# A change to a kernel

A Trainium2 kernel in raw Bass. Each change is traced through the code before it is run; then its result is given, and at the end why.

## The inputs

From the reference program:

~~~python
kernel_name = 'mk_conv_seq_d1_conv_nhwc128_r4_9134ee'
~~~

The reference program's inputs, by name, type and shape:

~~~text
x: float32 [8, 16, 128, 32]
L0_conv_g1: float32 [32]
L0_conv_b1: float32 [32]
L0_conv_qkv_w: float32 [32, 96]
L0_conv_qkv_b: float32 [96]
L0_conv_rpb: float32 [441, 4]
L0_conv_proj_w: float32 [32, 32]
L0_conv_proj_b: float32 [32]
L0_conv_g2: float32 [32]
L0_conv_b2: float32 [32]
L0_conv_fc1_w: float32 [32, 128]
L0_conv_fc1_b: float32 [128]
L0_conv_fc2_w: float32 [128, 32]
L0_conv_fc2_b: float32 [32]
~~~

## The kernel

This version passes the check below. Parts that the changes do not touch are left out, as marked.

~~~python
from contextlib import ExitStack
import concourse.bass as bass
from concourse import mybir
B, H, W, C = 8, 16, 128, 32
HEADS, HD = 4, 8
WH, WW, SHIFT = 4, 32, 2
TOK = WH * WW
GW = W // WW
NG = H // WH
WPI = GW * NG
F = 4 * C
IMG = WPI * C
SCALE = HD ** -0.5
EPS = 1e-5
SLOT_PARTS = ((0, 0, 0, 1, 2, 1), (2, 1, 0, 0, 0, 1))
HIGH, MID, LOW = 0, 1, 2
AUX = 6
NBUF = 3
ROW = GW * 2 * NG * TOK
PAIRS = B * WPI // 2
PPI = WPI // 2
GROUPS = PAIRS // 2
OCTETS = PAIRS // 4
LEAD = 4
AV_LAG = 2
NPROB = 4
_WIDTHS = dict(g1=1, b1=1, qkb=1, qks=1, colscale=128, wqk=128, ident=128, id3=32,
# ... lines 28 to 32 left out
NPCOL = _at
PSPLIT = PCOL["g2"][0]
def swin_kernel(nc, x, params, rel_i_in, rel_j_in, aux_in, scratch, rel_scratch, out):
    fp32, bf16 = mybir.dt.float32, mybir.dt.bfloat16
    ALU, ACT, AX = mybir.AluOpType, mybir.ActivationFunctionType, mybir.AxisListType
    with ExitStack() as ctx:
        def sb(name, shape, dt=fp32):
            return ctx.enter_context(nc.sbuf_tensor(name, shape, dt))
        def sem(name):
            return ctx.enter_context(nc.semaphore(name))
        def two(name):
            return [sem(name + "0"), sem(name + "1")]
        X = sb("X", [128, B * IMG])
        par = sb("par", [128, NPCOL])
        def P(name):
            lo, hi = PCOL[name]
            return par[:, lo:hi]
        rel_i = sb("rel_i", [128, 2, 2, TOK], bf16)
        rel_j = sb("rel_j", [128, GW, 2, 2, TOK], bf16)
# ... lines 52 to 94 left out
        def psum(name, cols):
            return ctx.enter_context(nc.psum_tensor(name, [128, cols], fp32))
        ps1, ps2, pq = psum("ps1", 1024), psum("ps2", 1024), psum("pq", 1024)
        pav, pch = psum("pav", 512), psum("pch", 512)
        Q0, Q1 = pq[:, 0:512], pq[:, 512:1024]
        FC1 = (ps1, pq, ps2)
        def first_home(j):
            return ps2 if j in (1, 3) else ps1
        def mlp_home(m, lo):
            return (pav, pch)[m % 2] if m < B - 1 else (Q1 if lo else Q0)
        d_x = [sem(f"d_x{b}") for b in range(B)]
        d_par, d_reli, d_relj = two("d_par"), sem("d_reli"), sem("d_relj")
# ... lines 107 to 119 left out
                                                   sem("pb_ready"))
        ident_ready, reli_ready = sem("ident_ready"), sem("reli_ready")
        relj_hi, relj_rest, relj_mid, relj_low = sem("relj_hi"), sem("relj_rest"), sem("relj_mid"), sem("relj_low")
        sum_done, mean_done, xc_done, sq_done = two("sum_done"), two("mean_done"), two("xc_done"), two("sq_done")
        vsum_done, var_done, rstd_done, yn_done = two("vsum_done"), two("var_done"), two("rstd_done"), two("yn_done")
        yTp_done = two("yTp_done")
        yT_done, yT2_done, xpb_done, xmb_done = sem("yT_done"), sem("yT2_done"), sem("xpb_done"), sem("xmb_done")
        qk_done, hi_done, rest_done = sem("qk_done"), sem("hi_done"), sem("rest_done")
        mid_done, lo_done, vp_done, va_done = sem("mid_done"), sem("lo_done"), sem("vp_done"), sem("va_done")
        s1_done, max_done, mT_done = sem("s1_done"), sem("max_done"), sem("mT_done")
        mhi_done, mmid_done = sem("mhi_done"), sem("mmid_done")
        s2_done, exp_done, av_done = sem("s2_done"), sem("exp_done"), sem("av_done")
        oT_done, otok_done, rec_done, on_done = sem("oT_done"), sem("otok_done"), sem("rec_done"), sem("on_done")
        onTp_done, onT_done, proj_done, x2_done = (sem("onTp_done"), sem("onT_done"), sem("proj_done"),
                                                   sem("x2_done"))
        fc1_done, gelu_done, fc2_done = sem("fc1_done"), sem("gelu_done"), sem("fc2_done")
        mtok_done, res_done, xT_done = sem("mtok_done"), sem("res_done"), sem("xT_done")
        rel_raw, rel_rest = prob[:, 2, 0:512], prob[:, 3, 0:512]
        block = ctx.enter_context(nc.Block())
        def after(eng, s, count):
            if count > 0:
                eng.wait_ge(s, count)
        def first_norm(n):
            return (1, 0) if n == 1 else (0, max(n - 1, 0))
        def second_norm(m):
            return 1, m + 1
        def img(b):
            return X[:, b * IMG:(b + 1) * IMG]
        def per_window(t):
            return t.rearrange("p (n c) -> p n c", c=C)
        def slot(n, i):
            return i if n == 0 else 1 - i
        def low_parts(n, i):
            return 2 * n + i if n else 1
        def gather_first(eng, part, qk):
            eng.wait_ge(d_scr[part], 16)
            eng.wait_ge((zero_q, zero_k)[qk][0], 1)
            for s in range(6):
                if SLOT_PARTS[qk][s] == part:
                    dst = (q_rows, k_rows)[qk][s:128:8, 0, :].rearrange("p (a n) -> p a n", n=512)
                    src = scratch[0, part].rearrange("u a k e n -> k e (u a) n")[qk]
                    eng.dma_start(dst[:, 4:8], src[:, 4:8]).then_inc(d_first, 16)
        def window_rows(P_, hh, wi):
            at = ((P_ % PPI // 2 * 2 + hh) * NG + 2 * (P_ % 2) + wi) * TOK
            return slice(at, at + TOK)
        def gathered(n):
            return 16 * (13 * (n // NBUF) + (12 if n % NBUF else 0))
        def gather(eng, n, part, qk):
            eng.wait_ge(d_scr[part], 16 * (n + 1))
            if n >= NBUF:
                eng.wait_ge(s2_done, PPI * (n - NBUF + 1))
            else:
                eng.wait_ge((zero_q, zero_k)[qk][n], 1)
            for s in range(6):
                if SLOT_PARTS[qk][s] == part:
                    dst = (q_rows, k_rows)[qk][s:128:8, n % NBUF, :].rearrange("p (a n) -> p a n", n=512)
                    src = scratch[n % 2, part].rearrange("u a k e n -> k e (u a) n")[qk]
                    eng.dma_start(dst, src).then_inc(d_qk[n % NBUF], 16)
        FIRST = -LEAD
        @block.sync
        def _(sp):
            sp.dma_start(img(0), x[:, 0:IMG]).then_inc(d_x[0], 16)
            sp.dma_start(img(1), x[:, IMG:2 * IMG]).then_inc(d_x[1], 16)
            sp.dma_start(par[:, PSPLIT:], params[:, PSPLIT:]).then_inc(d_par[1], 16)
            sp.dma_start(prob[:, 2, 0:512], rel_j_in).then_inc(d_relraw, 16)
            sp.dma_start(img(2), x[:, 2 * IMG:3 * IMG]).then_inc(d_x[2], 16)
            sp.dma_start(prob[:, 0, 0:512], rel_i_in).then_inc(d_reli, 16)
            sp.dma_start(aux_first[:].bitcast(fp32),
                         aux_in.rearrange("k j n -> (k j) n")[:, 0:ROW // 4].rearrange("r (a n) -> a r n", n=256)) \
                .then_inc(d_aux_first, 16)
            def aux_rows(i):
                lo = 0 if i else ROW // 2
                sp.wait_ge(zero_q[i], 1)
                sp.dma_start(q_rows[AUX:128:8, i, lo:].bitcast(fp32), aux_in[0, :, lo // 2:]).then_inc(d_aux[i], 16)
                sp.wait_ge(zero_k[i], 1)
                sp.dma_start(k_rows[AUX:128:8, i, lo:].bitcast(fp32), aux_in[1, :, lo // 2:]).then_inc(d_aux[i], 16)
            for i in range(2):
                aux_rows(i)
            sp.dma_start(img(3), x[:, 3 * IMG:4 * IMG]).then_inc(d_x[3], 16)
            for part in range(3):
                sp.wait_ge((relj_hi, relj_mid, relj_low)[part], 1)
                sp.dma_start(rel_scratch[part].rearrange("j c n -> c j n"), rel_parts[:, part, :]).then_inc(d_relscr, 16)
            def scatter(n, part):
                if n > 2:
                    sp.wait_ge(d_qk[(n - 2) % NBUF], gathered(n - 2))
                if n == 2:
                    sp.wait_ge(d_first, 192)
                sp.wait_ge((hi_done, mid_done, lo_done)[part], low_parts(n, 1) if part == LOW else 2 * n + 2)
                sp.dma_start(scratch[n % 2, part].rearrange("u a k e n -> (a k e) u n"),
                             parts[:, n % 2, part, :, :]).then_inc(d_scr[part], 16)
            def clear_max(n):
                sp.wait_ge(s2_done, PPI * (n - NBUF + 1))
                dst = q_rows[AUX:128:32, n % NBUF, :].bitcast(fp32)
                sp.dma_start(dst, aux_in[0, 0:1, :].to_broadcast([4, ROW // 2])).then_inc(d_qk[n % NBUF], 16)
            def send_max(k):
                b, wx = k // GW, k % GW
                for at, t, done in ((AUX, m_hi, mhi_done), (AUX + 32, m_mid, mmid_done)):
                    sp.wait_ge(done, k + 1)
                    sp.dma_start(q_rows[at:128:64, b % NBUF, wx * 1024:(wx + 1) * 1024],
                                 t[:, k % 2, :]).then_inc(d_m[k % 2], 16)
            def scatter_first(part):
                sp.wait_ge((hi_done, mid_done, lo_done)[part], low_parts(0, 1) if part == LOW else 2)
                sp.dma_start(scratch[0, part, 1].rearrange("a k e n -> (a k e) n"),
                             parts[:, 0, part, 1, :]).then_inc(d_scr[part], 16)
            scatter_first(HIGH)
            sp.wait_ge(d_relscr, 48)
            sp.dma_start(rel_j[0:96].rearrange("p c e h n -> p (c e h n)"),
                         rel_scratch.rearrange("a j c n -> (a j) (c n)")).then_inc(d_relj, 16)
            scatter_first(MID)
            gather_first(sp, HIGH, 0)
            scatter_first(LOW)
            gather_first(sp, HIGH, 1)
            gather_first(sp, LOW, 0)
            gather_first(sp, LOW, 1)
            for p in range(FIRST, PAIRS):
                b, s = p // PPI, p % PPI
                n = b + 2
                if p % 2 == 0 and 0 <= (p + 2) // 2 < GROUPS:
                    send_max((p + 2) // 2)
                if s == 0 and 2 <= b + 1 < B:
                    gather(sp, b + 1, LOW, 0)
                    gather(sp, b + 1, LOW, 1)
                if p == -2:
                    scatter(1, HIGH)
                    scatter(1, MID)
                    gather(sp, 1, HIGH, 0)
                if p == 0:
                    scatter(1, LOW)
                    gather(sp, 1, HIGH, 1)
                    gather(sp, 1, MID, 0)
                    gather(sp, 1, LOW, 0)
                    gather(sp, 1, LOW, 1)
                if p == 3:
                    aux_rows(2)
                if s == (1 if b else 3) and b + 4 < B:
                    sp.dma_start(img(b + 4), x[:, (b + 4) * IMG:(b + 5) * IMG]).then_inc(d_x[b + 4], 16)
                if 2 <= n < B:
                    if s == 3 and n >= NBUF:
                        clear_max(n)
                    if s == 4:
                        scatter(n, HIGH)
                    if s == 5:
                        scatter(n, MID)
                        gather(sp, n, HIGH, 0)
                    if s == 6:
                        scatter(n, LOW)
                        gather(sp, n, HIGH, 1)
                    if s == 7:
                        gather(sp, n, MID, 0)
                        gather(sp, n, MID, 1)
            for m in range(B - 1):
                sp.wait_ge(res_done, m + 1)
                sp.dma_start(out[:, m * IMG:(m + 1) * IMG], res[:, m % 2, :]).then_inc(d_out[m % 2], 16)
            for half in range(2):
                sp.wait_ge(res_done, B + half)
                sp.dma_start(out[:, (B - 1) * IMG + 256 * half:(B - 1) * IMG + 256 * (half + 1)],
                             res[:, 1, 256 * half:256 * (half + 1)]).then_inc(d_out[1], 16)
            sp.wait_ge(d_out[0], 16 * (B // 2))
            sp.wait_ge(d_out[1], 16 * (B // 2 + 1))
        @block.gpsimd
        def _(pool):
            pool.memset(sel[:].rearrange("p k s n -> p (k s n)").bitcast(fp32), 0.0).then_inc(sel_zero, 1)
            pool.memset(q_rows[:, 0, ROW // 2:].bitcast(fp32), 0.0).then_inc(zero_q[0], 1)
            pool.memset(neghalf[:], -0.5).then_inc(half_ready, 1)
            def values_home(i):
                pool.memset(va[:, i], 0.0).then_inc(va_ready, 1)
                pool.wait_ge(va_ready, 2 * i + 1)
                pool.memset(va[:, i, 16:].rearrange("p (n c) -> p n c", c=32)[:, :, HD:HD + 1],
                            1.0).then_inc(va_ready, 1)
            values_home(0)
            pool.wait_ge(half_ready, 1)
            pool.wait_ge(sel_zero, 1)
            pool.wait_ge(d_par[0], 16)
            for qk in range(2):
                lo = PCOL["id3"][0] + 16 * qk
                for part in range(4):
                    at = [i for i in range(7) if (SLOT_PARTS[qk] + (3,))[i] == part]
                    step = at[1] - at[0] if len(at) > 1 else 1
                    dst = sel[:, qk, part, :].rearrange("p (j s) -> p j s", s=8)[:, :, at[0]:at[-1] + 1:step]
                    pool.tensor_copy(dst, par[:, lo:lo + 16].unsqueeze(2).to_broadcast([128, 16, len(at)])) \
                        .then_inc(sel_ready, 1)
            def mean_of(t):
                i, seq = t
                pool.wait_ge(sum_done[i], seq + 1)
                after(pool, xc_done[i], seq)
                pool.tensor_scalar(mean[:, i, :], ssum[:, i, :], 1.0 / C, None, ALU.mult).then_inc(mean_done[i], 1)
            def variance_of(t):
                i, seq = t
                pool.wait_ge(vsum_done[i], seq + 1)
                after(pool, rstd_done[i], seq)
                pool.tensor_scalar(var[:, i, :], vsum[:, i, :], 1.0 / C, EPS, ALU.mult, ALU.add).then_inc(var_done[i], 1)
            def center(t, n):
                i, seq = t
                pool.wait_ge(mean_done[i], seq + 1)
                after(pool, yn_done[i], seq)
                pool.tensor_tensor(per_window(xc[:, i, :]), per_window(img(n)),
                                   mean[:, i, :].unsqueeze(2).to_broadcast([128, WPI, C]),
                                   ALU.subtract).then_inc(xc_done[i], 1)
            def power(t):
                i, seq = t
                pool.wait_ge(var_done[i], seq + 1)
                after(pool, yn_done[i], seq)
                pool.tensor_tensor(rstd[:, i, :], var[:, i, :], neghalf[:], ALU.pow).then_inc(rstd_done[i], 1)
            def scale(t):
                i, seq = t
                pool.wait_ge(rstd_done[i], seq + 1)
                pool.wait_ge(xc_done[i], seq + 1)
                if i == 1 and seq:
                    after(pool, yT2_done, seq - 1)
                else:
                    after(pool, yTp_done[i], seq)
                pool.tensor_tensor(per_window(yn[:, i, :]), per_window(xc[:, i, :]),
                                   rstd[:, i, :].unsqueeze(2).to_broadcast([128, WPI, C]),
                                   ALU.mult).then_inc(yn_done[i], 1)
            def low_part(n, i):
                pool.wait_ge(mid_done, 2 * n + i + 1)
                after(pool, d_scr[LOW], 16 * (n - 1))
                u = slot(n, i)
                pool.tensor_tensor(parts[:, n % 2, LOW, u, :], rest[:, u, :], parts[:, n % 2, MID, u, :],
                                   ALU.subtract).then_inc(lo_done, 1)
            def square(t):
                i, seq = t
                pool.wait_ge(xc_done[i], seq + 1)
                pool.wait_ge(vsum_done[i], seq)
                pool.tensor_tensor(sq[:, i, :], xc[:, i, :], xc[:, i, :], ALU.mult).then_inc(sq_done[i], 1)
            def add_proj_bias(b):
                pool.wait_ge(pb_ready, 1)
                pool.wait_ge(xc_done[first_norm(b)[0]], first_norm(b)[1] + 1)
                pool.tensor_tensor(per_window(img(b)), per_window(img(b)),
                                   pb[:].unsqueeze(1).to_broadcast([128, WPI, C]), ALU.add).then_inc(xpb_done, 1)
            def add_mlp_bias(m):
                pool.wait_ge(xc_done[1], m + 2)
                pool.tensor_tensor(per_window(img(m)), per_window(img(m)),
                                   P("fc2b").unsqueeze(1).to_broadcast([128, WPI, C]), ALU.add).then_inc(xmb_done, 1)
# ... lines 354 to 365 left out
            for p in range(0, PAIRS + 1):
                b, s = p // PPI, p % PPI
                n = b + 2
                if s == 0 and 0 <= b - 2 < B - 2:
# ... lines 370 to 399 left out
        def _(dve):
            dve.memset(zero[:], 0.0).then_inc(zero_ready, 1)
            dve.memset(k_rows[:, 0, ROW // 2:].bitcast(fp32), 0.0).then_inc(zero_k[0], 1)
            def sums(t, n):
                i, seq = t
                after(dve, xc_done[i], seq)
                dve.tensor_reduce(ssum[:, i, :], per_window(img(n)), AX.X, ALU.add).then_inc(sum_done[i], 1)
            def means(t, n):
                i, seq = t
                sums(t, n)
                dve.wait_ge(sum_done[i], seq + 1)
                dve.tensor_scalar(mean[:, i, :], ssum[:, i, :], 1.0 / C, None, ALU.mult).then_inc(mean_done[i], 1)
            def square_sums(t):
                i, seq = t
                dve.wait_ge(sq_done[i], seq + 1)
                after(dve, rstd_done[i], seq)
                dve.tensor_reduce(vsum[:, i, :], per_window(sq[:, i, :]), AX.X, ALU.add).then_inc(vsum_done[i], 1)
            def variances(t):
                i, seq = t
                square_sums(t)
                dve.wait_ge(vsum_done[i], seq + 1)
                dve.tensor_scalar(var[:, i, :], vsum[:, i, :], 1.0 / C, EPS, ALU.mult, ALU.add).then_inc(var_done[i], 1)
            def center(t, n):
                i, seq = t
                dve.wait_ge(mean_done[i], seq + 1)
                after(dve, yn_done[i], seq)
                dve.tensor_tensor(per_window(xc[:, i, :]), per_window(img(n)),
                                  mean[:, i, :].unsqueeze(2).to_broadcast([128, WPI, C]),
                                  ALU.subtract).then_inc(xc_done[i], 1)
            def scale(t):
                i, seq = t
                if i == 1 and seq:
                    after(dve, yT2_done, seq - 1)
                dve.wait_ge(rstd_done[i], seq + 1)
                dve.tensor_tensor(per_window(yn[:, i, :]), per_window(xc[:, i, :]),
                                  rstd[:, i, :].unsqueeze(2).to_broadcast([128, WPI, C]),
                                  ALU.mult).then_inc(yn_done[i], 1)
            def remainder(n, i, src):
                if n > 1:
                    dve.wait_ge(lo_done, low_parts(n - 1, i))
                elif n == 1:
                    dve.wait_ge((lo_done, lo_first)[i], 1)
                dve.wait_ge(hi_done, 2 * n + i + 1)
                u = slot(n, i)
                dve.scalar_tensor_tensor(rest[:, u, :], src, qk_bias[:], parts[:, n % 2, HIGH, u, :],
                                         ALU.add, ALU.subtract).then_inc(rest_done, 1)
            def row_max(j):
                k = j // 2
                if j % 2 == 0:
                    after(dve, mT_done, k - 1)
                dve.wait_ge(s1_done, j + 1)
                dst = negm[:, k % 2].rearrange("p (a g) -> p a g", g=NG)[:, :, 2 * (j % 2):2 * (j % 2) + 2]
                dve.tensor_reduce(dst, first_home(j)[:].rearrange("p (a u n) -> p a u n", u=2, n=TOK), AX.X, ALU.max,
                                  negate=True).then_inc(max_done, 1)
            def middle_max(k):
                dve.wait_ge(mhi_done, k + 1)
                after(dve, d_m[k % 2], 32 * (k // 2))
                dve.tensor_tensor(m_mid[:, k % 2, :], Q1[0:16, 0:TOK], m_hi[:, k % 2, :],
                                  ALU.subtract).then_inc(mmid_done, 1)
            def normalize(q):
                dve.wait_ge(otok_done, q + 1)
                o = pch[:].rearrange("p (n c) -> p n c", c=16)
                after(dve, on_done, q)
                dve.reciprocal(rec[:].unsqueeze(2), o[:, :, HD:HD + 1]).then_inc(rec_done, 1)
                dve.wait_ge(rec_done, q + 1)
                dve.tensor_tensor(onorm[:].rearrange("p (n d) -> p n d", d=HD), o[:, :, 0:HD],
                                  rec[:].unsqueeze(2).to_broadcast([128, 32, HD]), ALU.mult).then_inc(on_done, 1)
            def add_attention(q):
                dve.wait_ge(proj_done, q + 1)
                dve.wait_ge(xpb_done, q // 2 + 1)
                xs = img(q // 2).rearrange("p (g t c) -> p t g c", g=NG, t=GW)[:, 2 * (q % 2):2 * (q % 2) + 2]
                dve.tensor_tensor(xs, xs, pch[:, 0:256].rearrange("p (t g c) -> p t g c", t=2, g=NG),
                                  ALU.add).then_inc(x2_done, 1)
            def mlp_tokens(m, lo=0, hi=512):
                dve.wait_ge(fc2_done, m + 1 + lo // 256)
                after(dve, res_done, m)
                dve.transpose(m_tok[:, lo:hi], mlp_home(m, lo)[:, lo:hi]).then_inc(mtok_done, 1)
            def add_residual(m, lo=0, hi=512):
                dve.wait_ge(mtok_done, m + 1 + lo // 256)
                dve.wait_ge(xmb_done, m + 1)
                after(dve, d_out[m % 2], 16 * (m // 2))
                dve.tensor_tensor(res[:, m % 2, lo:hi], m_tok[:, lo:hi], img(m)[:, lo:hi], ALU.add).then_inc(res_done, 1)
            def channels_second(m):
                i, seq = second_norm(m)
                dve.wait_ge(yn_done[i], seq + 1)
                dve.transpose(yT2[:, m, :], yn[:, i, :]).then_inc(yT2_done, 1)
            def square(t):
                i, seq = t
                dve.wait_ge(xc_done[i], seq + 1)
                after(dve, vsum_done[i], seq)
                dve.tensor_tensor(sq[:, i, :], xc[:, i, :], xc[:, i, :], ALU.mult).then_inc(sq_done[i], 1)
# ... lines 491 to 495 left out
            dve.wait_ge(w_ready, 1)
            dve.tensor_scalar(wqk[:], wqk_c[:], P("g1"), None, ALU.mult).then_inc(w_ready, 1)
            variances(first_norm(0))
            dve.wait_ge(d_x[1], 16)
# ... lines 500 to 509 left out
            dve.tensor_copy(b1wide[:], P("b1").to_broadcast([128, 128])).then_inc(w_ready, 1)
            dve.tensor_scalar(wv[:], P("wv"), P("g1"), None, ALU.mult).then_inc(w_ready, 1)
            dve.tensor_scalar(w1[:], P("w1"), P("g2"), None, ALU.mult).then_inc(w_ready, 1)
            dve.wait_ge(d_x[2], 16)
            means(first_norm(2), 2)
            dve.wait_ge(relj_mid, 1)
            dve.tensor_tensor(rel_parts[:, LOW, :], rel_rest, rel_parts[:, MID, :], ALU.subtract).then_inc(relj_low, 1)
            scale(first_norm(1))
            dve.wait_ge(b_ready, 1)
            remainder(0, 0, pch[:])
            remainder(0, 1, pav[:])
            dve.wait_ge(b_ps, 2)
            dve.tensor_scalar(v_bias[:], Q0[:, 0:128], P("vb"), None, ALU.add).then_inc(b_ready, 1)
            dve.wait_ge(mid_done, 1)
            dve.wait_ge(rest_done, 1)
            dve.tensor_tensor(parts[:, 0, LOW, 0, :], rest[:, 0, :], parts[:, 0, MID, 0, :], ALU.subtract) \
                .then_inc(lo_first, 1)
            dve.tensor_tensor(f_bias[:], Q0[:, 128:129], P("fc1b"), ALU.add).then_inc(b_ready, 1)
            dve.wait_ge(pb_ps, 1)
            dve.tensor_tensor(pb[:], Q0[:, 256:256 + C], P("pb"), ALU.add).then_inc(pb_ready, 1)
            dve.wait_ge(sel_done, 1)
            dve.tensor_copy(k_rows[:, 0, 0:1024], ps2[:]).then_inc(k_first, 1)
            dve.wait_ge(sel_done, 2)
            dve.tensor_copy(k_rows[:, 0, 1024:1536], pch[:]).then_inc(k_first, 1)
            row_max(0)
            row_max(1)
            variances(first_norm(2))
            middle_max(0)
            row_max(2)
            row_max(3)
            remainder(1, 0, pav[:])
            remainder(1, 1, pch[:])
            def copy_oT(q):
                dve.wait_ge(av_done, 4 * q + 4)
                dve.wait_ge(otok_done, q)
                dve.tensor_copy(oT[:], pav[:]).then_inc(oT_done, 1)
            def copy_onT(q):
                dve.wait_ge(onTp_done, q + 1)
                dve.wait_ge(proj_done, q)
                dve.tensor_copy(onT[:], pch[:, 0:256]).then_inc(onT_done, 1)
            for p in range(PAIRS):
                b, s = p // PPI, p % PPI
                n = b + 2
                if p % 4 == 0 and 0 <= (p - 8) // 4 < OCTETS:
                    add_attention((p - 8) // 4)
                if s == 0 and 3 <= b + 3 < B:
                    dve.wait_ge(d_x[b + 3], 16)
                    sums(first_norm(b + 3), b + 3)
                if p % 4 == 2 and 0 <= (p - 6) // 4 < OCTETS:
                    normalize((p - 6) // 4)
                if p >= 0 and n < B and s in (1, 3):
                    remainder(n, s // 2, (Q1, Q0)[s // 2])
                if s == 6 and 0 <= b - 2 < B - 2:
                    channels_second(b - 2)
                if s == 4 and 0 <= b - 1 < B - 2:
                    dve.wait_ge(x2_done, 2 * b)
                    sums(second_norm(b - 1), b - 1)
                if s == 5 and 3 <= b + 3 < B:
                    square_sums(first_norm(b + 3))
                if s == 7 and 0 <= b - 1 < B - 2:
                    square_sums(second_norm(b - 1))
                if s == 7 and b == B - 1:
                    scale(second_norm(b - 1))
                if p % 2 == 0 and 0 <= (p + 2) // 2 < GROUPS:
                    middle_max((p + 2) // 2)
                if 0 <= p < PAIRS - LEAD:
                    row_max(p + LEAD)
                if s == 4 and b == B - 1:
                    dve.wait_ge(x2_done, 2 * b)
                    means(second_norm(b - 1), b - 1)
                    center(second_norm(b - 1), b - 1)
                    square(second_norm(b - 1))
                    variances(second_norm(b - 1))
            add_attention(OCTETS - 2)
            channels_second(B - 2)
            copy_oT(OCTETS - 1)
            normalize(OCTETS - 1)
            copy_onT(OCTETS - 1)
            mlp_tokens(0)
            add_attention(OCTETS - 1)
            dve.wait_ge(x2_done, OCTETS)
            means(second_norm(B - 1), B - 1)
            center(second_norm(B - 1), B - 1)
            add_residual(0)
            mlp_tokens(1)
            variances(second_norm(B - 1))
            add_residual(1)
            for m in range(2, B - 1):
                mlp_tokens(m)
                add_residual(m)
                if m == B - 5:
                    channels_second(B - 1)
                if m == B - 3:
                    dve.wait_ge(xmb_done, B)
                    dve.transpose(xT[:], img(B - 1)).then_inc(xT_done, 1)
            after(dve, d_out[(B - 1) % 2], 16 * ((B - 1) // 2))
            for half in range(2):
                lo, hi = 256 * half, 256 * (half + 1)
                dve.wait_ge(fc2_done, B + half)
                dve.transpose(res[:, (B - 1) % 2, lo:hi], mlp_home(B - 1, lo)[:, lo:hi]).then_inc(res_done, 1)
        @block.scalar
        def _(act):
            def square(t):
                i, seq = t
                act.wait_ge(xc_done[i], seq + 1)
                after(act, vsum_done[i], seq)
                act.activation(sq[:, i, :], xc[:, i, :], ACT.Square).then_inc(sq_done[i], 1)
            def copy_yT(n, src):
                i, seq = first_norm(n)
                act.wait_ge(yTp_done[i], seq + 1)
                after(act, vp_done, n - 1)
                act.activation(yT[:, n % 2, :], src, ACT.Copy).then_inc(yT_done, 1)
            def high_part(n, i, src):
                act.wait_ge(qk_done, n + 1)
                after(act, d_scr[HIGH], 16 * (n - 1))
                act.activation(parts[:, n % 2, HIGH, slot(n, i), :], src, ACT.Identity,
                               bias=qk_bias[:]).then_inc(hi_done, 1)
            def middle_part(n, i):
                act.wait_ge(rest_done, 2 * n + i + 1)
                after(act, d_scr[MID], 16 * (n - 1))
                act.activation(parts[:, n % 2, MID, slot(n, i), :], rest[:, slot(n, i), :], ACT.Copy).then_inc(mid_done, 1)
            def values(n):
                act.wait_ge(vp_done, n + 1)
                after(act, av_done, PPI * (n - 1))
                act.activation(va[:, n % 2, 16:].rearrange("p (n c) -> p n c", c=32)[:, :, 0:HD],
                               Q0.rearrange("p (n c) -> p n c", c=HD), ACT.Copy).then_inc(va_done, 1)
            def high_max(k):
                act.wait_ge(mT_done, k + 1)
                after(act, d_m[k % 2], 32 * (k // 2))
                act.activation(m_hi[:, k % 2, :], Q1[0:16, 0:TOK], ACT.Copy).then_inc(mhi_done, 1)
            def exponential(j):
                act.wait_ge(s2_done, j + 1)
                after(act, av_done, j - NPROB + 1)
                act.activation(prob[:, j % NPROB, :], ps2[:], ACT.Exp).then_inc(exp_done, 1)
            def gelu(m, half):
                act.wait_ge(fc1_done, 2 * m + half + 1)
                after(act, fc2_done, m - 1)
                act.activation(hT[m % 2][:, 1024 * half:1024 * (half + 1)], FC1[(2 * m + half) % 3][:], ACT.Gelu,
                               bias=f_bias[:]).then_inc(gelu_done, 1)
            act.dma_start(par[:, 0:PSPLIT], params[:, 0:PSPLIT]).then_inc(d_par[0], 16)
            act.wait_ge(zero_ready, 1)
            act.activation(k_rows[:, 1, :].bitcast(fp32), zero[:].to_broadcast([128, ROW // 2]),
                           ACT.Copy).then_inc(zero_k[1], 1)
            act.activation(q_rows[:, 1, :].bitcast(fp32), zero[:].to_broadcast([128, ROW // 2]),
                           ACT.Copy).then_inc(zero_q[1], 1)
            square(first_norm(0))
            act.wait_ge(d_par[0], 16)
            act.activation(ident_b[:], P("ident"), ACT.Copy).then_inc(ident_ready, 1)
            square(first_norm(1))
            act.wait_ge(d_par[1], 16)
            act.activation(id3_b[:], P("id3"), ACT.Copy).then_inc(ident_ready, 1)
            act.wait_ge(d_relraw, 16)
            act.activation(rel_parts[:, HIGH, :], rel_raw, ACT.Copy).then_inc(relj_hi, 1)
            copy_yT(0, Q0)
            act.wait_ge(relj_rest, 1)
            act.activation(rel_parts[:, MID, :], rel_rest, ACT.Copy).then_inc(relj_mid, 1)
            act.wait_ge(d_reli, 16)
            act.activation(rel_i[:].rearrange("p e h n -> p (e h n)"), prob[:, 0, 0:512],
                           ACT.Copy).then_inc(reli_ready, 1)
            act.wait_ge(b_ready, 1)
            high_part(0, 0, pch[:])
            high_part(0, 1, pav[:])
            middle_part(0, 0)
            copy_yT(1, Q1)
            middle_part(0, 1)
            act.wait_ge(sel_done, 1)
            act.activation(q_rows[:, 0, 0:1024], ps1[:], ACT.Copy).then_inc(q_first, 1)
            act.wait_ge(sel_done, 2)
            act.activation(k_rows[:, 0, 1536:2048], pav[:], ACT.Copy).then_inc(k_last, 1)
            act.activation(q_rows[:, 0, 1024:2048], pq[:], ACT.Copy).then_inc(q_first, 1)
            square(first_norm(2))
            gather_first(act, MID, 0)
            gather_first(act, MID, 1)
            for p in range(FIRST, PAIRS):
                b, s = p // PPI, p % PPI
                n = b + 2
                if p >= 0 and n < B:
                    if s == 0:
                        copy_yT(n, Q0)
                    if s == 1:
                        high_part(n, 0, Q1)
                    if s == 2:
                        high_part(n, 1, Q0)
                if p % 4 == 3 and 0 <= (p - 7) // 4 < OCTETS:
                    q = (p - 7) // 4
                    act.wait_ge(onTp_done, q + 1)
                    after(act, proj_done, q)
                    act.activation(onT[:], pch[:, 0:256], ACT.Copy).then_inc(onT_done, 1)
                if s == 5 and 1 <= b + 1 < B:
                    if b == 0:
                        act.wait_ge(va_ready, 4)
                    values(b + 1)
                if p % 4 == 1 and 0 <= (p - 5) // 4 < OCTETS:
                    q = (p - 5) // 4
                    act.wait_ge(av_done, 4 * q + 4)
                    after(act, otok_done, q)
                    act.activation(oT[:], pav[:], ACT.Copy).then_inc(oT_done, 1)
                if p % 2 == 0 and 0 <= (p + 2) // 2 < GROUPS:
                    high_max((p + 2) // 2)
                if 0 <= p < PAIRS:
                    exponential(p)
                if p == 0:
                    gather(act, 1, MID, 1)
                if p >= 0 and n < B and s in (1, 3):
                    middle_part(n, s // 2)
                if p == -1:
                    act.wait_ge(va_ready, 2)
                    values(0)
                    high_part(1, 0, pav[:])
                    high_part(1, 1, pch[:])
                    middle_part(1, 0)
                    middle_part(1, 1)
                if s == 3 and 3 <= b + 3 < B:
                    square(first_norm(b + 3))
                if s == 5 and 0 <= b - 1 < B - 2:
                    square(second_norm(b - 1))
            for m in range(B):
                gelu(m, 0)
                if m < B - 1:
                    gelu(m, 1)
            act.wait_ge(fc1_done, 2 * B)
            for lo in (0, 256):
                dst = hT[(B - 1) % 2][:, 1024:2048].rearrange("p (w n) -> p w n", n=512)[:, :, lo:lo + 256]
                src = FC1[(2 * B - 1) % 3][:].rearrange("p (w n) -> p w n", n=512)[:, :, lo:lo + 256]
                act.activation(dst, src, ACT.Gelu, bias=f_bias[:]).then_inc(gelu_done, 1)
        @block.tensor
        def _(pe):
            def transpose_first(n, dst):
                i, seq = first_norm(n)
                pe.wait_ge(yn_done[i], seq + 1)
                for g in range(NG):
                    mm = pe.transpose(dst[:, 128 * g:128 * (g + 1)], yn[:, i, 128 * g:128 * (g + 1)], P("ident"))
                mm.then_inc(yTp_done[i], 1)
            def project_qk(n, banks):
                pe.wait_ge(yT_done, n + 1)
                for u in range(2):
                    mm = pe.matmul(banks[u], wqk[64 * u:64 * (u + 1), :], yT[64 * u:64 * (u + 1), n % 2, :],
                                   start=True, stop=True)
                mm.then_inc(qk_done, 1)
            def project_v(n):
                for g in range(NG):
                    mm = pe.matmul(Q0[:, 128 * g:128 * (g + 1)], yT[:, n % 2, 128 * g:128 * (g + 1)], wv[:],
                                   start=True, stop=True)
                mm.then_inc(vp_done, 1)
            def transpose_max(k):
                pe.wait_ge(max_done, 2 * k + 2)
                if k:
                    pe.wait_ge(mmid_done, k)
                if k % 4 == 2 and 2 <= (k + 2) // 4 + 1 < B:
                    pe.wait_ge(rest_done, 2 * ((k + 2) // 4 + 1) + 1)
                else:
                    pe.wait_ge(yT_done, 2)
                pe.transpose(Q1[0:16, 0:TOK], negm[:, k % 2, :], P("ident")).then_inc(mT_done, 1)
            def bias_s1(j):
                home = first_home(j)
                if j < 2:
                    pe.wait_ge(q_first, 1)
                    pe.wait_ge(k_first, 1)
                elif j < LEAD:
                    after(pe, max_done, j - 1)
                else:
                    pe.wait_ge(max_done, j)
                for c in range(2):
                    for e in range(2):
                        pe.matmul(home[64 * c:64 * (c + 1), 512 * e:512 * (e + 1)],
                                  ident_b[64 * e:64 * (e + 1), 64 * e:64 * (e + 1)],
                                  rel_i[64 * e:64 * (e + 1), c].unsqueeze(2).to_broadcast([64, 2, 2, TOK]),
                                  start=True, stop=False)
            def scores_s1(j):
                b, home = j // PPI, first_home(j)
                if j == 2:
                    pe.wait_ge(q_first, 2)
                    pe.wait_ge(k_first, 2)
                    pe.wait_ge(k_last, 1)
                if j == 4:
                    pe.wait_ge(d_first, 192)
                if j == (0 if b else 4) + PPI * b and b < NBUF:
                    pe.wait_ge(d_aux[b], 32)
                if j % PPI == 0 and b:
                    pe.wait_ge(d_qk[b % NBUF], gathered(b))
                for hh in range(2):
                    for wi in range(2):
                        rows = window_rows(j, hh, wi)
                        at = 256 * hh + 128 * wi
                        for e in range(2):
                            mm = pe.matmul(home[:, 512 * e + at:512 * e + at + TOK],
                                           q_rows[64 * e:64 * e + 64, b % NBUF, rows],
                                           k_rows[64 * e:64 * e + 64, b % NBUF, rows],
                                           start=False, stop=hh == 1 and wi == 1)
                mm.then_inc(s1_done, 1)
            def bias_s2(j):
                if j == 0:
                    pe.wait_ge(max_done, LEAD)
                    pe.wait_ge(d_relj, 16)
                    pe.wait_ge(ident_ready, 2)
                after(pe, exp_done, j)
                for e in range(2):
                    for c in range(GW):
                        pe.matmul(ps2[32 * c:32 * (c + 1), 512 * e:512 * (e + 1)], id3_b[0:96, :],
                                  rel_j[0:96, c, e].unsqueeze(2).to_broadcast([96, 2, 2, TOK]),
                                  start=True, stop=False)
            def scores_s2(j):
                b, k = j // PPI, j // 2
                if j % 2 == 0:
                    pe.wait_ge(d_m[k % 2], 32 * (k // 2 + 1))
# ... lines 815 to 824 left out
            def weighted_values(j):
                b = j // PPI
                if j % PPI == 0:
                    pe.wait_ge(va_done, b + 1)
                if j % 4 == 0:
                    after(pe, oT_done, j // 4)
                if j == 0:
                    pe.wait_ge(rest_done, 4)
                pe.wait_ge(exp_done, j + 1)
                for wi in range(2):
                    g, wx = 2 * (j % 2) + wi, j % PPI // 2
                    for h in range(HEADS):
                        at = 16 * (1 - wi) + ((g * GW + wx) * HEADS + h) * 32
                        src = (h % 2) * 512 + (h // 2) * 256 + wi * 128
                        mm = pe.matmul(pav[32 * h:32 * (h + 1), 128 * (j % 4):128 * (j % 4 + 1)],
                                       va[:, b % 2, at:at + 32], prob[:, j % NPROB, src:src + 128],
                                       start=wi == 0, stop=wi == 1)
                mm.then_inc(av_done, 1)
            def fc1(m):
                pe.wait_ge(yT2_done, m + 1)
                if m == 0:
                    pe.wait_ge(max_done, PAIRS)
                    pe.wait_ge(mmid_done, GROUPS)
                    pe.wait_ge(va_done, B)
                else:
                    pe.wait_ge(gelu_done, 2 * m - 1)
                if m == 1:
# ... lines 852 to 858 left out
            def fc2_last():
                pe.wait_ge(xT_done, 1)
                for lo in (0, 256):
                    pe.matmul(mlp_home(B - 1, lo)[:, lo:lo + 256], P("ident"), xT[:, lo:lo + 256], start=True, stop=False)
                for half in range(2):
                    lo, hi = 256 * half, 256 * (half + 1)
                    pe.wait_ge(gelu_done, 2 * B + half)
                    for wx in range(GW):
                        mm = pe.matmul(mlp_home(B - 1, lo)[32 * wx:32 * (wx + 1), lo:hi], P("w2"),
                                       hT[(B - 1) % 2][:, 512 * wx + lo:512 * wx + hi], start=False, stop=True)
                    mm.then_inc(fc2_done, 1)
            def fc2(m):
                pe.wait_ge(gelu_done, 2 * m + (2 if m < B - 1 else 0))
                if m == 0:
                    pe.wait_ge(oT_done, OCTETS)
# ... lines 874 to 877 left out
                if m == B - 1:
                    return fc2_last()
                parts_of = ((0, 512),) if m < B - 1 else ((0, 256), (256, 512))
                for lo, hi in parts_of:
                    for wx in range(GW):
# ... lines 883 to 888 left out
            def keep_busy(count, home):
                for _ in range(count):
                    pe.matmul(home, P("ident"), P("ident"), start=True, stop=True)
            def select_rows(blocks, homes, spare=0):
                for part in (3, HIGH, MID, LOW):
# ... lines 894 to 898 left out
                    for qk in range(2):
                        for i, a in enumerate(blocks):
                            rows = slice(32 * a, 32 * a + 32)
                            src = aux_first[rows, :] if part == 3 else parts[rows, 0, part, 0, :]
                            mm = pe.matmul(homes[qk][i], sel[rows, qk, part, :], src, start=part == 3, stop=part == LOW)
                mm.then_inc(sel_done, 1)
            keep_busy(10, ps2[:, 0:128])
            transpose_first(0, Q0)
            keep_busy(2, Q1[:, 0:128])
            pe.wait_ge(w_ready, 2)
            project_qk(0, (pch[:], pav[:]))
            pe.wait_ge(w_ready, 4)
            pe.wait_ge(b_ready, 1)
            pe.wait_ge(yT_done, 1)
            pe.matmul(Q0[:, 0:128], P("wv"), b1wide[:], start=True, stop=True)
            pe.matmul(Q0[:, 128:129], P("w1")[0:32, :], P("b2")[0:32, :], start=True, stop=True).then_inc(b_ps, 1)
            transpose_first(1, Q1)
            pe.wait_ge(sel_ready, 8)
            pe.wait_ge(d_aux_first, 16)
            select_rows((0, 1), ((ps1[:, 0:512], ps1[:, 512:1024]), (ps2[:, 0:512], ps2[:, 512:1024])), spare=1)
            pe.wait_ge(b_ready, 3)
            pe.matmul(Q0[:, 256:256 + C], v_bias[:], P("wpb"), start=True, stop=True).then_inc(pb_ps, 1)
            keep_busy(2, Q1[:, 0:128])
            pe.wait_ge(pb_ready, 1)
            pe.wait_ge(yT_done, 2)
            pe.wait_ge(hi_done, 2)
            pe.wait_ge(rest_done, 2)
            select_rows((2, 3), ((Q0, Q1), (pch[:], pav[:])))
            pe.wait_ge(reli_ready, 1)
            pe.wait_ge(ident_ready, 1)
            def tokens_first(q):
                pe.wait_ge(oT_done, q + 1)
                after(pe, x2_done, q)
                for u in range(4):
                    mm = pe.transpose(pch[:, 128 * u:128 * (u + 1)], oT[:, 128 * u:128 * (u + 1)], P("ident"))
                mm.then_inc(otok_done, 1)
            def channels_first(q):
                pe.wait_ge(on_done, q + 1)
                for t in range(2):
                    mm = pe.transpose(pch[:, 128 * t:128 * (t + 1)], onorm[:, 128 * t:128 * (t + 1)], P("ident"))
                mm.then_inc(onTp_done, 1)
            def project_out(q):
                pe.wait_ge(onT_done, q + 1)
                for t in range(2):
                    mm = pe.matmul(pch[:, 128 * t:128 * (t + 1)], onT[:, 128 * t:128 * (t + 1)], P("wp"),
                                   start=True, stop=True)
                mm.then_inc(proj_done, 1)
            for p in range(FIRST, PAIRS):
                b, s = p // PPI, p % PPI
                n = b + 2
                if p % 4 == 3 and 0 <= (p - 7) // 4 < OCTETS:
                    channels_first((p - 7) // 4)
                if p % 4 == 0 and 0 <= (p - 8) // 4 < OCTETS:
                    project_out((p - 8) // 4)
                if p >= 0 and n < B:
                    if s == 0 and b:
                        pe.wait_ge(va_done, n - 1)
                        transpose_first(n, Q0)
                    if s == 1:
                        pe.wait_ge(mmid_done, (p - 1 + 2) // 2 + 1)
                        project_qk(n, (Q0, Q1))
                if p % 4 == 2 and 0 <= (p - 6) // 4 < OCTETS:
                    tokens_first((p - 6) // 4)
                if s == 5 and 1 <= b + 1 < B:
                    if n < B:
                        pe.wait_ge(rest_done, 2 * n + 2)
                    project_v(b + 1)
                if p < 0:
                    bias_s1(p + LEAD)
                    scores_s1(p + LEAD)
                if p == -3:
                    pe.wait_ge(q_first, 2)
                    keep_busy(3, Q0[:, 0:128])
                if p == -1:
                    project_v(0)
                if 0 <= p - AV_LAG < PAIRS:
                    weighted_values(p - AV_LAG)
                if 0 <= p < PAIRS:
                    bias_s2(p)
                if p % 2 == 0 and 0 <= (p + 2) // 2 < GROUPS:
                    transpose_max((p + 2) // 2)
                if p == -2:
                    pe.wait_ge(k_first, 2)
                    pe.wait_ge(k_last, 1)
                    project_qk(1, (pch[:], pav[:]))
                if 0 <= p < PAIRS - LEAD:
                    bias_s1(p + LEAD)
                if p == 0:
                    pe.wait_ge(va_done, n - 1)
                    transpose_first(n, Q0)
                if 0 <= p < PAIRS:
                    scores_s2(p)
                if 0 <= p < PAIRS - LEAD:
                    scores_s1(p + LEAD)
                if p == PAIRS - 2:
                    fc1(0)
            project_out(OCTETS - 2)
            weighted_values(PAIRS - 2)
            weighted_values(PAIRS - 1)
            tokens_first(OCTETS - 1)
            fc1(1)
            channels_first(OCTETS - 1)
            fc2(0)
            project_out(OCTETS - 1)
            fc1(2)
            fc2(1)
            for m in range(3, B):
                fc1(m)
                fc2(m - 1)
            fc2(B - 1)
def _to_tokens(x):
    import numpy as np
    x = np.roll(x, (-SHIFT, -SHIFT), axis=(1, 2))
    x = x.reshape(B, NG, WH, GW, WW, C).transpose(2, 4, 0, 1, 3, 5)
    return np.ascontiguousarray(x.reshape(TOK, B * IMG))
def _from_tokens(y):
    import numpy as np
    y = y.reshape(WH, WW, B, NG, GW, C).transpose(2, 3, 0, 4, 1, 5).reshape(B, H, W, C)
    return np.ascontiguousarray(np.roll(y, (SHIFT, SHIFT), axis=(1, 2)))
def _pack(p):
    import numpy as np
    a = np.zeros((128, NPCOL), np.float32)
    def put(name, v):
        lo, hi = PCOL[name]
        a[:, lo:hi] = v
    def part(name):
        lo, hi = PCOL[name]
        return a[:, lo:hi]
    for n, k in (("g1", "g1"), ("b1", "b1"), ("g2", "g2"), ("b2", "b2")):
        put(n, np.tile(p[k], GW)[:, None])
    put("fc1b", p["fc1_b"][:, None])
    scale = np.tile(np.repeat([SCALE, 1.0], 16), 4).astype(np.float32)
    put("qks", scale[:, None])
    put("colscale", scale[None, :])
    put("vb", np.tile(p["qkv_b"][2 * C:], GW)[:, None])
    put("pb", p["proj_b"][None, :])
    put("fc2b", p["fc2_b"][None, :])
    put("ident", np.eye(128, dtype=np.float32))
    put("w1", np.tile(p["fc1_w"], (GW, 1)))
    put("w2", p["fc2_w"])
    put("id3", np.tile(np.eye(32, dtype=np.float32), (4, 1)))
# ... lines 1040 to 1051 left out
    for gp in range(2):
        for h in range(HEADS):
            for wi in range(2):
                at, g = 64 * gp + 16 * h + 8 * wi, 2 * gp + wi
                wp[at:at + HD, C * g:C * (g + 1)] = p["proj_w"][HD * h:HD * (h + 1)]
    return a
def _rel(rpb):
    import numpy as np
    t = rpb.T.reshape(2, 2, 2 * WH - 1, 2 * WW - 1)
    y, xx = np.divmod(np.arange(TOK), WW)
    dy, dx = y[:, None] - y[None, :] + WH - 1, xx[:, None] - xx[None, :] + WW - 1
    full = t[:, :, dy, dx]
    by_i = full.transpose(1, 2, 0, 3).reshape(2, 2, 64, 2, TOK).transpose(0, 2, 1, 3, 4)
    by_j = full.transpose(3, 1, 0, 2)
    return [np.ascontiguousarray(by_i.reshape(TOK, 512)), np.ascontiguousarray(by_j.reshape(TOK, 512))]
def _aux():
    import numpy as np
# ... lines 1069 to 1072 left out
    for wx in range(GW):
        for g in range(NG):
            region = 2 * (below & (g == NG - 1)) + (right & (wx == GW - 1))
            for e in range(2):
                k[8 * e, wx, :, g] = 1.0
                k[8 * e + 4, wx, :, g] = 1.0
                for i, d in enumerate((1, 2, 3, 5)):
                    q[8 * e + d, wx, :, g] = (region == i)[None, :]
                    k[8 * e + d, wx, :, g] = -100.0 * (region != i)[None, :]
    both = np.stack([q, k]).reshape(2, 16, ROW)
    bits = both.view(np.uint32) >> 16
    packed = bits[..., 0::2] | (bits[..., 1::2] << 16)
    return np.ascontiguousarray(packed.astype(np.uint32)).view(np.float32)
def kernel(**inputs):
    import numpy as np
# ... lines 1088 to 1093 left out
    ins = [nc.dram_tensor(k, v.shape, mybir.dt.float32, kind="ExternalInput").ap() for k, v in arrays.items()]
    scratch = nc.dram_tensor("slots", (2, 3, 2, 4, 2, 16, 512), mybir.dt.bfloat16, kind="Internal").ap()
    out = nc.dram_tensor("y_tok", (TOK, B * IMG), mybir.dt.float32, kind="ExternalOutput").ap()
    rel_scratch = nc.dram_tensor("bias_parts", (3, 32, GW, 512), mybir.dt.bfloat16, kind="Internal").ap()
    swin_kernel(nc, *ins, scratch, rel_scratch, out)
    r = run_bass_kernel_spmd(nc, [arrays], core_ids=[0])
    return _from_tokens(r.results[0]["y_tok"])
~~~

## The check

Each version is built for the chip and then run in the instruction-level simulator with its race detector on. The run must end, and the outputs must be finite and agree with the reference within bounds. A version can fail by a data race, a semaphore race, a deadlock, NaN or inf, wrong values, a read of memory that it has not written, or a refusal by the build. The simulator fills memory that was never written with NaN and refuses most reads of bytes that still belong to an earlier tile.

## Change 1, to the kernel above

~~~diff
--- before.py
+++ after.py
@@ -176,6 +176,13 @@
                     src = scratch[n % 2, part].rearrange("u a k e n -> k e (u a) n")[qk]
                     eng.dma_start(dst, src).then_inc(d_qk[n % NBUF], 16)
         FIRST = -LEAD
+        def max_group(p):
+            if p == FIRST + 2:
+                return 0
+            if p < 0 or p % PPI not in (0, 3, 5, 7):
+                return None
+            k = p // 2 + 1 if p % PPI == 0 else (p + 1) // 2
+            return k if k < GROUPS else None
         @block.sync
         def _(sp):
             sp.dma_start(img(0), x[:, 0:IMG]).then_inc(d_x[0], 16)
@@ -234,8 +241,8 @@
             for p in range(FIRST, PAIRS):
                 b, s = p // PPI, p % PPI
                 n = b + 2
-                if p % 2 == 0 and 0 <= (p + 2) // 2 < GROUPS:
-                    send_max((p + 2) // 2)
+                if max_group(p) is not None:
+                    send_max(max_group(p))
                 if s == 0 and 2 <= b + 1 < B:
                     gather(sp, b + 1, LOW, 0)
                     gather(sp, b + 1, LOW, 1)
@@ -570,8 +577,8 @@
                     square_sums(second_norm(b - 1))
                 if s == 7 and b == B - 1:
                     scale(second_norm(b - 1))
-                if p % 2 == 0 and 0 <= (p + 2) // 2 < GROUPS:
-                    middle_max((p + 2) // 2)
+                if max_group(p) is not None:
+                    middle_max(max_group(p))
                 if 0 <= p < PAIRS - LEAD:
                     row_max(p + LEAD)
                 if s == 4 and b == B - 1:
@@ -704,8 +711,8 @@
                     act.wait_ge(av_done, 4 * q + 4)
                     after(act, otok_done, q)
                     act.activation(oT[:], pav[:], ACT.Copy).then_inc(oT_done, 1)
-                if p % 2 == 0 and 0 <= (p + 2) // 2 < GROUPS:
-                    high_max((p + 2) // 2)
+                if max_group(p) is not None:
+                    high_max(max_group(p))
                 if 0 <= p < PAIRS:
                     exponential(p)
                 if p == 0:
@@ -963,6 +970,8 @@
                     if n < B:
                         pe.wait_ge(rest_done, 2 * n + 2)
                     project_v(b + 1)
+                if p % 2 == 1 and max_group(p) is not None:
+                    transpose_max(max_group(p))
                 if p < 0:
                     bias_s1(p + LEAD)
                     scores_s1(p + LEAD)
@@ -975,9 +984,8 @@
                     weighted_values(p - AV_LAG)
                 if 0 <= p < PAIRS:
                     bias_s2(p)
-                if p % 2 == 0 and 0 <= (p + 2) // 2 < GROUPS:
-                    transpose_max((p + 2) // 2)
-                if p == -2:
+                if p % PPI == 0 or p == -2:
+                    transpose_max(max_group(p))
                     pe.wait_ge(k_first, 2)
                     pe.wait_ge(k_last, 1)
                     project_qk(1, (pch[:], pav[:]))
~~~

### Trace

1. Hunks in order.
 a. New helper `max_group(p)`: maps a loop trip to a max group. With B=8, GW=4, NG=4: WPI=16, PPI=8, PAIRS=64, GROUPS=32, FIRST=-4.
 b. sync: `send_max` follows the helper (q_rows, m_hi, m_mid, d_m).
 c. vector: `middle_max` follows it (reads Q1 and m_hi, writes m_mid, increments mmid_done).
 d. scalar: `high_max` follows it (reads Q1, writes m_hi, increments mhi_done).
 e. tensor: odd trips call `transpose_max` before `bias_s1`/`weighted_values` (writes Q1, increments mT_done).
 f. tensor: the even-trip `transpose_max` and the separate `if p == -2:` become one block, `if p % PPI == 0 or p == -2:`, holding `transpose_max`, two waits and `project_qk(1, (pch[:], pav[:]))` (writes pch and pav, increments qk_done).

2. Group schedule. p=-2 gives 0; p=0 gives 1; p=3 gives 2; p=5 gives 3; p=7 gives 4; p=8 gives 5; p=11 gives 6. At p=56 the value is 29, and at 61 it is 31; p=63 gives 32, hence None. Every group 0..31 occurs once, in order, on all four engines. On the tensor queue odd groups-trips go through hunk e and trips 0, 8, ..., 56 and -2 through hunk f, so `max_group` is never None in f.

3. Do the later groups deadlock?
 - `transpose_max(2)` at p=3 waits `max_done` for 6, met by `row_max(5)` on vector trip 1 from `scores_s1(5)` on tensor trip 1. It waits `mmid_done` for 2, from vector trip 0, and `rest_done` for 5, from `remainder(2, 0, Q1)` on vector trip 1.
 - `row_max(8)` on trip 4 waits `mT_done` for 3, given by group 2 at p=3; `row_max(12)` on trip 8 waits for 5, given by group 4 at p=7; `row_max(14)` on trip 10 waits for 6, given at p=8.
 - `project_qk(n)` at p=9 waits `mmid_done` for (9-1+2)//2+1=6, given by group 5 of trip 8.
 - `scores_s2(4)` needs group 2 through d_m[0] and that is sent on sync trip 3; j=10 needs group 5, sent at p=8. The rest of scores_s2 is left out.
 No cycle appears in these counts.

4. Is Q1 still protected with groups on trips 3, 5, 7? Group 2 overwrites Q1 after `project_qk(2)` put data there at p=1. Its readers are `high_part(2, 0, Q1)` and `remainder(2, 0, Q1)`; the wait `rest_done >= 5` covers the second, and the second waits `hi_done`, which covers the first. Later groups wait `mmid_done >= k`, and `middle_max` itself waits `mhi_done`, so both Q1 readers of the former group are finished. The retiming of the groups closes by these lines, provided qk_done still means what it says.

5. Hunk f: how often does the block's tail run? Before, `project_qk(1, (pch[:], pav[:]))` sat under `if p == -2:` and ran once. Now the three old body lines, unchanged in indentation, are under `if p % PPI == 0 or p == -2:`. The loop therefore runs them at p=-2, 0, 8, 16, ..., 56: nine times. Each extra run writes all 512 columns of pch and pav with start=True and adds one to qk_done.

6. Trip p=0 first: who still uses pch and pav? Image 1's projection from p=-2 is read by scalar on trip -1, `high_part(1, 0, pav[:])` and `high_part(1, 1, pch[:])`, and by vector, `remainder(1, 0, pav[:])` and `remainder(1, 1, pch[:])`, placed after `row_max(3)`. Does tensor wait for these readers before its second write?
 Tensor waits from p=-2 up to that matmul: `max_done >= 2` and `yT_done >= 2` in `transpose_max(0)`, `k_first`, `k_last`, `yT_done >= 2` in the first `project_qk(1)`, those of `bias_s1`/`scores_s1` for j=2 and 3 (max_done at most 2, q_first, k_first, k_last), none in `project_v(0)`, then in `bias_s2(0)` `max_done >= 4`, `d_relj`, `ident_ready`, then in `transpose_max(1)` `max_done >= 4`, `mmid_done >= 1`, `yT_done >= 2`, then `k_first`, `k_last` and `yT_done >= 2` again.

7. Could one of those imply the reads by a chain? max_done reaches 4 at `row_max(3)`, which stands before both remainder calls on the vector queue, so it orders neither. mmid_done of 1 comes from `middle_max(0)`, earlier still. On scalar, `high_max(0)` stands on trip -2 and the two `high_part(1, ...)` on trip -1, after it; thus mhi_done does not cover them. d_relj comes from a sync load after `d_relscr`, unrelated. No wait on hi_done of 4 or rest_done of 4 precedes the write. The line that supplies such a wait is in `weighted_values(0)`, `pe.wait_ge(rest_done, 4)`, and it is issued on trip 2, two trips later.

8. So at p=0 the tensor write into pav and pch is unordered with the scalar and vector reads. That the matmul would produce equal values does not order it: yT[1] still holds image 1, but the access conflicts regardless. The Trainium skill's PSUM page says that a tensor write and a scalar or vector read of one bank and quadrant at once is a collision and that the hardware does not arbitrate; ordering must come from a semaphore.

9. Remaining effects, briefly. qk_done is 3 after p=0, so scalar's `act.wait_ge(qk_done, n + 1)` for n=2 can pass before `project_qk(2, (Q0, Q1))` at p=1 has run; `high_part(2, 0, Q1)` then reads Q1 unordered with that matmul's write. At p=8, `project_qk(1, ...)` overwrites pav after `weighted_values(4)`..`(6)` have stored columns 0..383 of octet 1, whose copy `copy oT` is on trip 9; values there would be lost. pch is also hit around `project_out(0)` at p=8, whose output `add_attention(0)` reads, with no wait for it. All increments of qk_done come from the one tensor queue in order, so these are premature passes rather than mixed increments from several engines.

10. Weighing. The helper and the moved max groups hold together, and no wait is left without its count, so a hang is not indicated. The first fault met is the repeated projection at p=0: an unordered write of pav and pch against reads by scalar and vector, present in the order itself on every schedule. Wrong values at p=8 come later. The forecast is a data race on PSUM.

Verdict before the run: it fails with a data race (chance of passing: 2 in 100).

### Result

The version failed with a data race.

~~~text
PsumBankConflict: PSUM bank conflict (core 0): PE WRITE(pch) and the earlier Activation READ(pch) both use PSUM bank 7, partitions 0-31, and nothing orders them: the earlier instruction is Activation instruction #28 and engine PE is only synchronized with Activation instructions through #25.
Prior Instruction I-1517 : ACT Activation wait:S[qk_done]>=2 out=[dt.bfloat16@parts_set+3072:[[6144, 128], [1, 512]]] in=[dt.float32@pch_set:[[512, 128], [1, 512]], dt.float32@qk_bias_set:[[1, 128], [1, 1]], 1, 0] func=ActivationFunctionType.Identity  update:S[hi_done]++1
Current Instruction I-2260 :  PE Matmult wait:S[yT_done]>=2 out=[dt.float32@pch_set:[[512, 128], [1, 512]]] in=[dt.float32@yT_set+512:[[1024, 64], [1, 512]], dt.float32@wqk_s_set:[[128, 64], [1, 128]]] start_tensor_calc=True stop_tensor_calc=True tile_size=(64, 128) tile_position=(0, 0) 
~~~

## Trying a fix

Steps 5 to 8 found it: I-2260, waiting for yT_done>=2, is the repeated project_qk(1) at p=0. I-1517 is high_part(1, 1, pch[:]), Activation #28; PE is synchronized only through #25. The projection needs its own guard, p == -2.

~~~diff
--- before.py
+++ after.py
@@ -987,4 +987,5 @@
                 if p % PPI == 0 or p == -2:
                     transpose_max(max_group(p))
+                if p == -2:
                     pe.wait_ge(k_first, 2)
                     pe.wait_ge(k_last, 1)
~~~

The projection of image 1 runs once again, so pch and pav get no extra writes and qk_done counts one per image. The retimed groups stay: group 2 waits for rest_done>=5, row_max(8) finds mT_done at 3 after trip 3, and project_qk(3) finds mmid_done at 6 after trip 8. A second fault could sit in a left-out line that relied on the old even trips, but the printed counts close, so a pass is likely. Chance of passing: 91 in 100.

The patched version passed the check.

The run confirms that with one projection the race is gone and that the retimed groups end with correct values in the simulator; the patched version was not run on a chip. The patch cures the fault: the extra writes themselves are gone, no wait is added and no part of the intended retiming is given up. The printed lines show no other place to mend. The forecast's worry about left-out lines did not come true.

## Why change 1 failed

The deciding rule, from the message and the Trainium skill's PSUM page, is that two engines on one bank and quadrant must be ordered by a semaphore. Before the change, `project_qk(1, (pch[:], pav[:]))` ran once, and the next writers of these banks came after the `mmid_done` wait for 2 on trip 1 and the `rest_done` wait for 4 on trip 2. A chip would be harmed (not run): beyond a possible collision, the p = 8 projection overwrites pav columns 0..383 before `oT` is copied on trip 9.

The trace in hindsight. Steps 5 to 7 decided it, and they hold: nine runs of the block, then the list of tensor waits before the second write, none reaching scalar past `high_max(0)`. Recounted: the nine trips, the groups 29, 31 and None at p = 56, 61 and 63, the six `mmid_done` at p = 9, and pav columns 0..383 at p = 8. The patched version keeps the new group schedule, so in the simulator it settles the deadlock and Q1 doubts of steps 3 and 4, which left part of `scores_s2` unseen. The early `qk_done` pass and the pav and pch overwrites of step 9 are absent from the patched version; neither was run separately.

To carry over. When a change merges or widens a loop condition, list every statement left in its body and count the trips on which each now runs. For each extra PSUM write, find the waits that order it, directly or through a chain, after every earlier access of another engine to the same bank and quadrant. Check also that whatever it overwrites has already been read.
